# A change to a kernel

A Trainium2 kernel in raw Bass. Each change is traced through the code before it is run; then its result is given, and at the end why.

## The inputs

From the reference program:

~~~python
kernel_name = 'mk_xattn_ffn_d1_seqx_r4_76f07a'
~~~

The reference program's inputs, by name, type and shape:

~~~text
x: float32 [4, 1024, 256]
ctx_1024: float32 [4, 77, 256]
L0_xattn_Wq: float32 [256, 256]
L0_xattn_bq: float32 [256]
L0_xattn_Wk: float32 [256, 16]
L0_xattn_bk: float32 [16]
L0_xattn_Wv: float32 [256, 16]
L0_xattn_bv: float32 [16]
L0_xattn_Wo: float32 [256, 256]
L0_xattn_bo: float32 [256]
L0_ffn_W1: float32 [256, 1024]
L0_ffn_b1: float32 [1024]
L0_ffn_W2: float32 [1024, 256]
L0_ffn_b2: float32 [256]
~~~

## The kernel

This version passes the check below. Parts that the changes do not touch are left out, as marked.

~~~python
import concourse.bass as bass
from concourse import mybir
from contextlib import ExitStack
F32 = mybir.dt.float32
F32R = mybir.dt.float32r
ALU = mybir.AluOpType
ACT = mybir.ActivationFunctionType
AX = mybir.AxisListType
P = 128
NB, SEQ, D = 4, 1024, 256
KEYS = 77
HEADS, DH = 16, 16
FF = 1024
BLK = 512
NT = BLK // P
NBLK = NB * SEQ // BLK
BLK_PER_B = SEQ // BLK
KC = D // P
FC = FF // P
HH = P // DH
HALVES = HEADS // HH
GH = HH // 2
SROW = HH * KEYS
GROUPS = HEADS // GH
GD = GH * DH
GROW = GH * KEYS
PC = -(-SROW // P)
PW = PC * P
PAIRS = 3
UNITS = HALVES * NT
# ... lines 31 to 36 stand in the diff
    out_blk = out.rearrange("b (c t p) d -> (b c) p t d", t=NT, p=P)
    stack = ExitStack()
    def sb(name, shape, dt=F32):
        return stack.enter_context(nc.sbuf_tensor(name, shape, dt))
    def sem(name):
        return stack.enter_context(nc.semaphore(name))
    def f(ap):
        return ap.bitcast(F32)
    with stack:
        ident = sb("ident", [P, P])
        wq = sb("wq", [P, 2, KC, D], F32R)
        wo = sb("wo", [P, 2, KC, D], F32R)
        w1 = sb("w1", [P, 2, KC, FF], F32R)
        w2 = sb("w2", [P, 2, FC, D], F32R)
        bq_sb = sb("bq_sb", [GD, GROUPS])
        b1_sb = sb("b1_sb", [P, FC])
        bk_sb = sb("bk_sb", [P, 1])
        bo_bc = sb("bo_bc", [P, D])
        b2_bc = sb("b2_bc", [P, D])
        bv_bc = sb("bv_bc", [KEYS, DH])
        eps_sb = sb("eps_sb", [P, 1])
        k_rep = sb("k_rep", [P, 2, NB * KEYS])
        v_rows = sb("v_rows", [P, PC, 2, NB, DH])
        p_mask = sb("p_mask", [P, HH])
        k_mask = sb("k_mask", [P, GH])
        v_mask = sb("v_mask", [P, 2, PAIRS, GH])
        k_cur = sb("k_cur", [P, 2, GH, KEYS], F32R)
        v_cur = sb("v_cur", [P, 2, PAIRS, 2, P], F32R)
        x_sb = sb("x_sb", [P, NT, D])
        xb = sb("xb", [P, NT, D])
        xn = sb("xn", [P, NT, D])
        xnT = sb("xnT", [P, 2, KC, BLK], F32R)
        qT = sb("qT", [P, GROUPS, BLK], F32R)
        s_sub = sb("s_sub", [P, 2, PW])
        e_f = sb("e_f", [P, 2, PW])
        pT = sb("pT", [P, 2, HALVES, PC, BLK], F32R)
        att = sb("att", [P, HALVES, BLK])
        attT = sb("attT", [P, 2, HALVES, BLK], F32R)
        smax = sb("smax", [P, 2, HH])
        x2 = sb("x2", [P, NT, D])
        x2b = sb("x2b", [P, NT, D])
        xn2 = sb("xn2", [P, NT, D])
        x2nT = sb("x2nT", [P, 2, KC, BLK], F32R)
        h_f = sb("h_f", [P, 2, BLK])
        st = [sb(f"st{n}", [P, NT, 6]) for n in (1, 2)]
        mv = [sb(f"mv{n}", [P, NT, 2]) for n in (1, 2)]
        nmean = [sb(f"nmean{n}", [P, NT]) for n in (1, 2)]
        lnv = [sb(f"lnv{n}", [P, NT]) for n in (1, 2)]
        rstd = [sb(f"rstd{n}", [P, NT]) for n in (1, 2)]
        y2 = [sb(f"y2_{n}", [P, NT]) for n in (1, 2)]
# ... lines 87 to 92 stand in the diff
            w1_raw = tmp("w1_raw", [P, KC, FF])
            w2_raw = tmp("w2_raw", [P, FC, D])
            wo_raw = tmp("wo_raw", [P, KC, D])
            wq_raw = tmp("wq_raw", [P, KC, D])
            ctx_sb = tmp("ctx_sb", [KEYS, NB, D])
            ctxT = tmp("ctxT", [P, KC, NB * KEYS])
            wk_raw = tmp("wk_raw", [P, KC, DH])
            wk_rep = tmp("wk_rep", [P, KC, HH, DH])
            wv_sb = tmp("wv_sb", [P, KC, DH])
            v_f = tmp("v_f", [KEYS, NB, DH])
            v_all = tmp("v_all", [KEYS, 2, NB, DH])
        hT = sb("hT", [P, 2, FC, BLK], F32R)
        sel = x2b[0:KEYS, :, :].rearrange("k t d -> k (t d)")[:, 0:PW]
        s_ps = stack.enter_context(nc.psum_tensor("s_ps", [P, 4, 512], F32))
        t_ps = stack.enter_context(nc.psum_tensor("t_ps", [P, 2, 512], F32))
        g_ps = stack.enter_context(nc.psum_tensor("g_ps", [P, 2, 512], F32))
        t_flat = t_ps[:, :, :].rearrange("p a b -> p (a b)")
        kv_loaded, wk_loaded = sem("kv_loaded"), sem("wk_loaded")
        kv_bias_loaded, bias_loaded, ffn_bias_loaded = sem("kv_bias_loaded"), sem("bias_loaded"), sem("ffn_bias_loaded")
        wq_loaded, wo_loaded = sem("wq_loaded"), sem("wo_loaded")
# ... lines 113 to 119 stand in the diff
        lnv_done = [sem(f"lnv{n}_done") for n in (1, 2)]
        rstd_done = [sem(f"rstd{n}_done") for n in (1, 2)]
        refined = [sem(f"refined{n}") for n in (1, 2)]
        xn_done, xn2_done = sem("xn_done"), sem("xn2_done")
        xb_done, x2b_done = sem("xb_done"), sem("x2b_done")
        xnT_ps, xnT_hi, xnT_lo = sem("xnT_ps"), sem("xnT_hi"), sem("xnT_lo")
# ... lines 126 to 137 stand in the diff
                      w1[:, LO, c, h * 512:(h + 1) * 512], w1_loaded) for c in range(KC) for h in range(2)]
        w2_pieces = [(w2_raw[:, c:c + 2, :], w2[:, HI, c:c + 2, :], w2[:, LO, c:c + 2, :], w2_loaded)
                     for c in range(0, FC, 2)]
        pieces = w1_pieces + w2_pieces
        assert len(pieces) == UNITS
# ... lines 143 to 148 stand in the diff
            eng.dma_start(wq_raw[:, :, :], Wq.rearrange("(c p) n -> p c n", p=P)).then_inc(wq_loaded, 16)
            for h in range(HH):
                eng.dma_start(bk_sb[h * DH:(h + 1) * DH, :], bk.rearrange("(d a) -> d a", a=1)).then_inc(kv_bias_loaded, 16)
            eng.dma_start(bv_bc[:, :], bv.partition_broadcast(KEYS)).then_inc(kv_bias_loaded, 16)
            eng.dma_start(bq_sb[:, :], bq.rearrange("(g p) -> p g", p=GD), allow_slow_non_contiguous=True).then_inc(bias_loaded, 16)
            eng.dma_start(bo_bc[:, :], bo.partition_broadcast(P)).then_inc(bias_loaded, 16)
            eng.dma_start(wo_raw[:, :, :], Wo.rearrange("(c p) n -> p c n", p=P)).then_inc(wo_loaded, 16)
            eng.dma_start(w1_raw[:, :, :], W1.rearrange("(c p) n -> p c n", p=P)).then_inc(w1_loaded, 16)
            eng.dma_start(w2_raw[:, :, :], W2.rearrange("(c p) n -> p c n", p=P)).then_inc(w2_loaded, 16)
            eng.dma_start(b1_sb[:, :], b1.rearrange("(m p) -> p m", p=P), allow_slow_non_contiguous=True).then_inc(ffn_bias_loaded, 16)
            eng.dma_start(b2_bc[:, :], b2.partition_broadcast(P)).then_inc(ffn_bias_loaded, 16)
# ... lines 160 to 167 stand in the diff
            load_next(0)
            load_next(1)
            store(0)
            with eng.Fori(2, NBLK - 1) as i:
# ... lines 172 to 179 stand in the diff
                n = len(steps) * len(PASSES)
                j = 0
                for s in steps:
                    for a, b in PASSES:
# ... lines 184 to 195 stand in the diff
                        lambda b, c: xnT[:, b, c, :], range(KC)).then_inc(q_ps, 1)
            def scores(u):
                hf, t = divmod(u, NT)
                for j in range(2):
                    for a in (HI, LO):
                        last = nc.tensor.matmul(s_ps[:, 2 * (u % 2) + j, 0:GROW],
                                                qT[:, 2 * hf + j, t * P:(t + 1) * P],
                                                k_cur[:, a, :, :].rearrange("p h k -> p (h k)"),
                                                start=(a == HI), stop=(a == LO))
                last.then_inc(score_ps, 1)
# ... lines 206 to 226 stand in the diff
                    eng.wait_ge(sub_done, 8 * i + k + 1)
                    if k >= 1:
                        eng.wait_ge(e_done, 8 * i + k)
                    for c in range(PC):
                        last = nc.tensor.transpose(t_flat[:, c * P:(c + 1) * P],
                                                   s_sub[:, k % 2, c * P:(c + 1) * P], ident[:, :])
                    last.then_inc(subT_ps, 1)
                    if k + 2 < UNITS:
                        scores(k + 2)
                eng.wait_ge(v_ready, i + 1)
# ... lines 237 to 251 stand in the diff
                    eng.wait_ge(xnT_lo, 2 * (i + 2))
                eng.wait_ge(att_lo, 2 * (i + 1))
                for tp in range(2):
                    for t in (2 * tp, 2 * tp + 1):
                        last = mm3(t_ps[:, tp, (t % 2) * D:(t % 2 + 1) * D],
                                   lambda a, c: attT[:, a, c, t * P:(t + 1) * P],
                                   lambda b, c: wo[:, b, c, :], range(KC))
                    last.then_inc(o_ps, 1)
# ... lines 260 to 282 stand in the diff
            last.then_inc(setup_pe, 1)
            for b in range(NB):
                for c in range(KC):
                    last = nc.tensor.matmul(s_ps[0:KEYS, 3, b * DH:(b + 1) * DH],
# ... lines 287 to 298 stand in the diff
                                        sel[:, c * P:(c + 1) * P],
                                        v_all[:, :, :, :].rearrange("k a b d -> k (a b d)"),
                                        start=True, stop=True)
            last.then_inc(setup_pe, 1)
            eng.wait_ge(q_lo, GROUPS)
            eng.wait_ge(k_ready, 1)
# ... lines 305 to 321 stand in the diff
            eng.dma_start(wk_raw[:, :, :], Wk.rearrange("(c p) n -> p c n", p=P)).then_inc(wk_loaded, 16)
            eng.dma_start(wv_sb[:, :, :], Wv.rearrange("(c p) n -> p c n", p=P)).then_inc(wk_loaded, 16)
            eng.preload_act_table_set("natural_log_exp_and_others")
            def inv_std(n, i):
                eng.wait_ge(nmean_done[n], i + 1)
                nc.scalar.activation(lnv[n][:, :], mv[n][:, :, 1], ACT.Ln, bias=eps_sb[:, :]).then_inc(lnv_done[n], 1)
                eng.wait_ge(lnv_done[n], i + 1)
                nc.scalar.activation(rstd[n][:, :], lnv[n][:, :], ACT.Exp, scale=-0.5).then_inc(rstd_done[n], 1)
            def rows_high(dst, ps_done, done, i):
                for c in range(KC):
                    eng.wait_ge(ps_done, 2 * i + c + 1)
                    nc.scalar.activation(dst[:, HI, c, :], t_ps[:, c, :], ACT.Copy).then_inc(done, 1)
            def query_high(i, m):
                eng.wait_ge(q_ps, 2 * i + m + 1)
                for j in range(2):
                    nc.scalar.activation(qT[0:GD, 2 * m + j, :], s_ps[j * GD:(j + 1) * GD, m, :], ACT.Identity,
# ... lines 338 to 345 stand in the diff
                                     bias=b1_sb[:, k:k + 1]).then_inc(hf_done, 1)
            def step(i, ffn, more):
                for k in range(UNITS):
                    if ffn:
                        hidden(i - 1, k)
                    hf, t = divmod(k, NT)
                    eng.wait_ge(subT_ps, 8 * i + k + 1)
                    src = t_flat[:, 0:PW].rearrange("p (c t) -> p c t", t=P)
# ... lines 354 to 360 stand in the diff
                        raw, high, _, loaded = pieces[k]
                        eng.wait_ge(loaded, 16)
                        nc.scalar.activation(high, raw, ACT.Copy).then_inc(w_hi, 1)
                if more:
                    inv_std(0, i + 1)
                for g in range(4):
                    num, den = group_part(g)
                    hf = g // 2
                    eng.wait_ge(pv_ps, 4 * i + g + 1)
                    nc.scalar.activation(att[num, hf, :], s_ps[den, g, :], ACT.Ln).then_inc(log_done, 1)
                    eng.wait_ge(log_done, 4 * i + g + 1)
                    nc.scalar.activation(att[num, hf, :], att[num, hf, :], ACT.Exp, scale=-1.0).then_inc(inv_done, 1)
                    if g == 2:
                        att_high(i, 0)
                if more:
                    rows_high(xnT, xnT_ps, xnT_hi, i + 1)
                att_high(i, 1)
                if more:
                    query_high(i + 1, 0)
                    inv_std(1, i)
                    query_high(i + 1, 1)
                else:
                    inv_std(1, i)
                rows_high(x2nT, x2nT_ps, x2nT_hi, i)
            def att_high(i, hf):
                eng.wait_ge(att_done, 4 * i + 2 * hf + 2)
# ... lines 387 to 393 stand in the diff
            nc.scalar.activation(k_rep[:, HI, :].bitcast(F32R), s_ps[:, 2, 0:NB * KEYS], ACT.Identity,
                                 bias=bk_sb[:, :]).then_inc(setup_act, 1)
            eng.wait_ge(wq_loaded, 16)
            nc.scalar.activation(wq[:, HI, :, :], wq_raw[:, :, :], ACT.Copy).then_inc(w_hi, 1)
            rows_high(xnT, xnT_ps, xnT_hi, 0)
            eng.wait_ge(wo_loaded, 16)
            nc.scalar.activation(wo[:, HI, :, :], wo_raw[:, :, :], ACT.Copy).then_inc(w_hi, 1)
# ... lines 401 to 403 left out
            step(0, False, True)
            eng.wait_ge(ffn_bias_loaded, 32)
            step(1, True, True)
            with eng.Fori(2, NBLK - 1) as i:
                step(i, True, True)
            step(NBLK - 1, True, False)
            for k in range(FC):
                hidden(NBLK - 1, k)
        @block.vector
        def _(eng):
            def stats(n, src, i, tiles):
                for t in tiles:
                    nc.vector.bn_stats(st[n][:, t, :], src[:, t, :]).then_inc(stats_done[n], 1)
            def moments(n, i):
                for t in range(NT):
                    nc.vector.bn_aggr(mv[n][:, t, :], st[n][:, t, :]).then_inc(aggr_done[n], 1)
                eng.wait_ge(aggr_done[n], 4 * (i + 1))
                nc.vector.tensor_scalar(nmean[n][:, :], mv[n][:, :, 0], -1.0, None, ALU.mult).then_inc(nmean_done[n], 1)
            def normed(n, dst, src, done, i):
                eng.wait_ge(rstd_done[n], i + 1)
                nc.vector.tensor_tensor(y2[n][:, :], rstd[n][:, :], rstd[n][:, :], ALU.mult).then_inc(refined[n], 1)
                eng.wait_ge(refined[n], 4 * i + 1)
                nc.vector.scalar_tensor_tensor(vy2[n][:, :], mv[n][:, :, 1], EPS, y2[n][:, :],
                                               ALU.add, ALU.mult).then_inc(refined[n], 1)
                eng.wait_ge(refined[n], 4 * i + 2)
                nc.vector.tensor_scalar(corr[n][:, :], vy2[n][:, :], -0.5, 1.5, ALU.mult, ALU.add).then_inc(refined[n], 1)
                eng.wait_ge(refined[n], 4 * i + 3)
                nc.vector.tensor_tensor(istd[n][:, :], rstd[n][:, :], corr[n][:, :], ALU.mult).then_inc(refined[n], 1)
                eng.wait_ge(refined[n], 4 * i + 4)
                for t in range(NT):
                    nc.vector.tensor_scalar(dst[:, t, :], src[:, t, :], nmean[n][:, t:t + 1],
                                            istd[n][:, t:t + 1], ALU.add, ALU.mult).then_inc(done, 1)
            def rows_low(dst, high_done, done, i):
                for c in range(KC):
                    eng.wait_ge(high_done, 2 * i + c + 1)
                    nc.vector.tensor_tensor(dst[:, LO, c, :], t_ps[:, c, :], f(dst[:, HI, c, :]),
                                            ALU.subtract).then_inc(done, 1)
            def query_low(i, m):
                for j in range(2):
                    g = 2 * m + j
                    eng.wait_ge(q_hi, GROUPS * i + g + 1)
                    nc.vector.scalar_tensor_tensor(qT[GD:P, g, :], s_ps[j * GD:(j + 1) * GD, m, :],
# ... lines 446 to 451 stand in the diff
                                        e_f[:, k % 2, :].rearrange("p (c t) -> p c t", t=P),
                                        f(pT[:, HI, hf, :, t * P:(t + 1) * P]), ALU.subtract).then_inc(p_lo, 1)
            def att_low(i, hf):
                eng.wait_ge(att_hi, 2 * i + hf + 1)
# ... lines 456 to 476 stand in the diff
                        eng.wait_ge(subT_ps, 8 * i + k - 1)
                    eng.wait_ge(max_done, 8 * i + k + 1)
# ... lines 479 to 496 stand in the diff
                    num, _ = group_part(g)
                    eng.wait_ge(inv_done, 4 * i + g + 1)
                    nc.vector.tensor_tensor(att[num, g // 2, :], s_ps[num, g, :], att[num, g // 2, :],
                                            ALU.mult).then_inc(att_done, 1)
                    if g == 2:
                        att_low(i, 0)
                if more:
# ... lines 504 to 534 stand in the diff
            moments(0, 0)
            normed(0, xn, x_sb, xn_done, 0)
            eng.wait_ge(kv_bias_loaded, 16 * (HH + 1))
# ... lines 538 to 546 stand in the diff
            nc.vector.scalar_tensor_tensor(k_rep[:, LO, :].bitcast(F32R), s_ps[:, 2, 0:NB * KEYS], bk_sb[:, :],
                                           k_rep[:, HI, :], ALU.add, ALU.subtract).then_inc(setup_dve, 1)
            eng.wait_ge(w_hi, 1)
            nc.vector.tensor_tensor(wq[:, LO, :, :], wq_raw[:, :, :], f(wq[:, HI, :, :]),
                                    ALU.subtract).then_inc(w_lo, 1)
            rows_low(xnT, xnT_hi, xnT_lo, 0)
            eng.wait_ge(w_hi, 2)
            nc.vector.tensor_tensor(wo[:, LO, :, :], wo_raw[:, :, :], f(wo[:, HI, :, :]),
                                    ALU.subtract).then_inc(w_lo, 1)
            eng.wait_ge(bias_loaded, 32)
            query_low(0, 0)
            query_low(0, 1)
            eng.wait_ge(setup_pe, 4)
            nc.vector.tensor_copy(v_rows[:, 0:4, :, :, :].rearrange("p c a b d -> p (c a b d)"),
# ... lines 561 to 573 stand in the diff
                return nc.gpsimd.tensor_tensor(dst[:, :, :], src[:, :, :],
                                               row[:, :].unsqueeze(1).broadcast_to([P, NT, D]), ALU.add)
            def keys(i):
                b = i // BLK_PER_B
                for a in (HI, LO):
                    last = nc.gpsimd.tensor_tensor(
                        k_cur[:, a, :, :], k_rep[:, a, bass.ds(b * KEYS, KEYS)].unsqueeze(1).broadcast_to([P, GH, KEYS]),
                        k_mask[:, :].unsqueeze(2).broadcast_to([P, GH, KEYS]), ALU.mult)
                last.then_inc(k_ready, 1)
            def values(i):
                b = i // BLK_PER_B
                for gg in range(2):
                    num, _ = group_part(gg)
                    for a in (HI, LO):
                        last = nc.gpsimd.tensor_tensor(
                            v_cur[:, gg, :, a, num].rearrange("p j (h d) -> p j h d", d=DH),
                            v_rows[:, 2 * gg:2 * gg + PAIRS, a, bass.ds(b, 1), :].broadcast_to([P, PAIRS, GH, DH]),
                            v_mask[:, gg, :, :].unsqueeze(3).broadcast_to([P, PAIRS, GH, DH]), ALU.mult)
# ... lines 592 to 609 stand in the diff
                    eng.wait_ge(pv_ps, 4 * (i + 1))
                    values(i + 1)
# ... lines 612 to 617 stand in the diff
                                    base=0, pattern=[[-1, P]], channel_multiplier=1).then_inc(setup_pool, 1)
            nc.gpsimd.memset(sel[:, SROW:PW], 0.0)
# ... lines 620 to 625 stand in the diff
            nc.gpsimd.affine_select(out=p_mask[:, :], in_=p_mask[:, :], compare_op=ALU.is_ge, fill=0.0,
                                    base=0, pattern=[[-DH, HH]], channel_multiplier=1).then_inc(setup_pool, 1)
            row = [[2 * P - GROW, 2], [P, PAIRS], [-KEYS, GH]]
            nc.gpsimd.affine_select(out=v_mask[:, :, :, :], in_=v_mask[:, :, :, :], compare_op=ALU.is_ge, fill=0.0,
                                    base=0, pattern=row, channel_multiplier=1).then_inc(setup_pool, 1)
            eng.wait_ge(setup_pool, 6)
            nc.gpsimd.affine_select(out=p_mask[:, :], in_=p_mask[:, :], compare_op=ALU.is_ge, fill=0.0,
                                    base=DH - 1, pattern=[[DH, HH]], channel_multiplier=-1).then_inc(setup_pool, 1)
# ... lines 634 to 637 left out
            nc.gpsimd.tensor_tensor(k_mask[:, :], p_mask[:, 0:GH], p_mask[:, GH:HH], ALU.add).then_inc(setup_pool, 1)
            for gg in range(2):
                _, den = group_part(gg)
                for a in (HI, LO):
                    dst = v_cur[:, gg, :, a, den].rearrange("p j (h d) -> p j h d", d=DH)
# ... lines 643 to 654 stand in the diff
            step(1, True, True, False)
# ... lines 656 to 665 stand in the diff
    import numpy as _np
    import concourse.bacc as _bacc
    from concourse import mybir as _mybir
    from concourse.bass_utils import run_bass_kernel_spmd as _run
    nc = _bacc.Bacc("TRN2", target_bir_lowering=False, num_devices=1)
# ... lines 671 to 675 left out
    out = nc.dram_tensor("out_dram", (NB, SEQ, D), F32, kind="ExternalOutput").ap()
# ... lines 677 to 679 left out
~~~

## The check

Each version is built for the chip and then run in the instruction-level simulator with its race detector on. The run must end, and the outputs must be finite and agree with the reference within bounds. A version can fail by a data race, a semaphore race, a deadlock, NaN or inf, wrong values, a read of memory that it has not written, or a refusal by the build. The simulator fills memory that was never written with NaN and refuses most reads of bytes that still belong to an earlier tile.

## Change 1, to the kernel above

~~~diff
--- before.py
+++ after.py
@@ -31,6 +31,10 @@
 SCALE = float(DH) ** -0.5
 EPS = 1e-5
 HI, LO = 0, 1
+POOL_UNITS = (1, 3, 5)
+STAT_UNITS = (1, 3, 5, 6)
+POOL_HIDDEN = (3, 6)
+WARM = (9, 5, 6)
 PASSES = ((HI, HI), (LO, HI), (HI, LO))
 def xattn_ffn(nc, x, ctx, Wq, bq, Wk, bk, Wv, bv, Wo, bo, W1, b1, W2, b2, out):
     x_blk = x.rearrange("b (c t p) d -> (b c) p t d", t=NT, p=P)
@@ -87,6 +91,7 @@
         vy2 = [sb(f"vy2_{n}", [P, NT]) for n in (1, 2)]
         corr = [sb(f"corr{n}", [P, NT]) for n in (1, 2)]
         istd = [sb(f"istd{n}", [P, NT]) for n in (1, 2)]
+        count2 = sb("count2", [P, NT])
         with ExitStack() as early:
             def tmp(name, shape):
                 return early.enter_context(nc.sbuf_tensor(name, shape, F32))
@@ -113,7 +118,8 @@
         w1_loaded, w2_loaded = sem("w1_loaded"), sem("w2_loaded")
         x_loaded, out_stored = sem("x_loaded"), sem("out_stored")
         setup_pool, setup_dve, setup_act, setup_pe = (sem(f"setup_{e}") for e in ("pool", "dve", "act", "pe"))
-        w_hi, w_lo = sem("w_hi"), sem("w_lo")
+        wk_repeated = sem("wk_repeated")
+        w_hi, w_lo, w_lo_pool = sem("w_hi"), sem("w_lo"), sem("w_lo_pool")
         stats_done = [sem(f"stats{n}_done") for n in (1, 2)]
         aggr_done = [sem(f"aggr{n}_done") for n in (1, 2)]
         nmean_done = [sem(f"nmean{n}_done") for n in (1, 2)]
@@ -126,12 +132,14 @@
         q_ps, q_hi, q_lo = sem("q_ps"), sem("q_hi"), sem("q_lo")
         k_ready, v_ready = sem("k_ready"), sem("v_ready")
         score_ps, max_done, sub_done = sem("score_ps"), sem("max_done"), sem("sub_done")
-        subT_ps, p_hi, e_done, p_lo = sem("subT_ps"), sem("p_hi"), sem("e_done"), sem("p_lo")
+        subT_ps, p_hi, e_done = sem("subT_ps"), sem("p_hi"), sem("e_done")
+        p_lo, p_lo_pool = sem("p_lo"), sem("p_lo_pool")
         pv_ps, log_done, inv_done, att_done = sem("pv_ps"), sem("log_done"), sem("inv_done"), sem("att_done")
         att_hi, att_lo = sem("att_hi"), sem("att_lo")
         o_ps, x2_done = sem("o_ps"), sem("x2_done")
         x2nT_ps, x2nT_hi, x2nT_lo = sem("x2nT_ps"), sem("x2nT_hi"), sem("x2nT_lo")
         h_ps, h_hi, hf_done, h_lo = sem("h_ps"), sem("h_hi"), sem("hf_done"), sem("h_lo")
+        h_hi_pool = sem("h_hi_pool")
         y_ps, out_done = sem("y_ps"), sem("out_done")
         block = stack.enter_context(nc.Block())
         w1_pieces = [(w1_raw[:, c, h * 512:(h + 1) * 512], w1[:, HI, c, h * 512:(h + 1) * 512],
@@ -143,6 +151,11 @@
         def group_part(g):
             a = (g % 2) * 64
             return slice(a, a + 64), slice(64 - a, 128 - a)
+        def prob_low_done(i, k):
+            before = [u for u in POOL_UNITS if u < k]
+            if k in POOL_UNITS:
+                return p_lo_pool, len(POOL_UNITS) * i + len(before) + 1
+            return p_lo, (UNITS - len(POOL_UNITS)) * i + k - len(before) + 1
         @block.sync
         def _(eng):
             eng.dma_start(x_sb[:, :, :], x_blk[0]).then_inc(x_loaded, 16)
@@ -160,8 +173,8 @@
             def load_next(i):
                 eng.wait_ge(xb_done, i + 1)
                 eng.dma_start(x_sb[:, :, :], x_blk[i + 1]).then_inc(x_loaded, 16)
-            def store(i):
-                for tp in range(2):
+            def store(i, pairs=range(2)):
+                for tp in pairs:
                     eng.wait_ge(out_done, 2 * i + tp + 1)
                     eng.dma_start(out_blk[i][:, 2 * tp:2 * tp + 2, :],
                                   x2b[:, 2 * tp:2 * tp + 2, :]).then_inc(out_stored, 16)
@@ -172,8 +185,11 @@
                 load_next(i)
                 store(i - 1)
             store(NBLK - 2)
-            store(NBLK - 1)
-            eng.wait_ge(out_stored, 32 * NBLK)
+            store(NBLK - 1, [0])
+            for t in range(2, NT):
+                eng.wait_ge(out_done, 2 * (NBLK - 1) + t)
+                eng.dma_start(out_blk[NBLK - 1][:, t, :], x2b[:, t, :]).then_inc(out_stored, 16)
+            eng.wait_ge(out_stored, 32 * NBLK + 16)
         @block.tensor
         def _(eng):
             def mm3(o, lhs, rhs, steps):
@@ -184,12 +200,14 @@
                         last = nc.tensor.matmul(o, lhs(a, s), rhs(b, s), start=(j == 0), stop=(j == n - 1))
                         j += 1
                 return last
-            def transpose_rows(src, done):
-                for c in range(KC):
-                    for t in range(NT):
-                        last = nc.tensor.transpose(t_ps[:, c, t * P:(t + 1) * P],
-                                                   src[:, t, c * P:(c + 1) * P], ident[:, :])
-                    last.then_inc(done, 1)
+            def transpose_rows(src, src_done, done, i):
+                for t in range(NT):
+                    eng.wait_ge(src_done, 4 * i + t + 1)
+                    for c in range(KC):
+                        tr = nc.tensor.transpose(t_ps[:, c, t * P:(t + 1) * P],
+                                                 src[:, t, c * P:(c + 1) * P], ident[:, :])
+                        if t == NT - 1:
+                            tr.then_inc(done, 1)
             def queries():
                 for m in range(KC):
                     mm3(s_ps[:, m, :], lambda a, c: wq[:, a, c, m * P:(m + 1) * P],
@@ -206,21 +224,22 @@
             def ffn_in(k):
                 mm3(g_ps[:, k % 2, :], lambda a, c: w1[:, a, c, k * P:(k + 1) * P],
                     lambda b, c: x2nT[:, b, c, :], range(KC)).then_inc(h_ps, 1)
-            def ffn_out(tp, ps=g_ps, waits=None):
-                def hidden_rows(a, k, t):
-                    if waits is not None and t == 2 * tp and a == HI:
+            def ffn_out(t, ps=g_ps, waits=None):
+                def hidden_rows(a, k):
+                    if waits is not None and a == HI:
                         eng.wait_ge(h_lo, waits + k + 1)
                     return hT[:, a, k, t * P:(t + 1) * P]
-                for t in (2 * tp, 2 * tp + 1):
-                    last = mm3(ps[:, tp, (t % 2) * D:(t % 2 + 1) * D],
-                               lambda a, k: hidden_rows(a, k, t),
-                               lambda b, k: w2[:, b, k, :], range(FC))
-                last.then_inc(y_ps, 1)
-            def step(i, ffn, more):
+                mm3(ps[:, t // 2, (t % 2) * D:(t % 2 + 1) * D], hidden_rows,
+                    lambda b, k: w2[:, b, k, :], range(FC)).then_inc(y_ps, 1)
+            def step(i, ffn, more, ffn_before=True):
                 if ffn:
                     eng.wait_ge(x2nT_lo, 2 * i)
+                    if not ffn_before:
+                        eng.wait_ge(w_lo_pool, len(pieces))
                 for k in range(UNITS):
                     if ffn:
+                        if k == 1 and ffn_before:
+                            eng.wait_ge(out_done, 2 * (i - 1))
                         if k >= 2:
                             eng.wait_ge(hf_done, 8 * (i - 1) + k - 1)
                         ffn_in(k)
@@ -237,15 +256,17 @@
                 for g in range(4):
                     hf, gg = divmod(g, 2)
                     if gg == 0:
-                        eng.wait_ge(p_lo, 8 * i + NT * (hf + 1))
+                        for last_unit in (max(u for u in range(NT * (hf + 1)) if (u in POOL_UNITS) == pool)
+                                          for pool in (False, True)):
+                            eng.wait_ge(*prob_low_done(i, last_unit))
                     mm3(s_ps[:, g, :], lambda a, j: v_cur[:, gg, j, a, :],
                         lambda b, j: pT[:, b, hf, 2 * gg + j, :], range(PAIRS)).then_inc(pv_ps, 1)
                 if more:
-                    eng.wait_ge(xn_done, 4 * (i + 2))
-                    transpose_rows(xn, xnT_ps)
+                    transpose_rows(xn, xn_done, xnT_ps, i + 1)
                 if ffn:
                     eng.wait_ge(h_lo, 8 * i)
                     ffn_out(0)
+                    ffn_out(1)
                 if not ffn:
                     eng.wait_ge(w_lo, 2)
                 if more:
@@ -260,23 +281,31 @@
                 if more:
                     queries()
                 if ffn:
-                    ffn_out(1)
-                eng.wait_ge(xn2_done, 4 * (i + 1))
-                transpose_rows(xn2, x2nT_ps)
+                    ffn_out(2)
+                transpose_rows(xn2, xn2_done, x2nT_ps, i)
                 if more:
                     eng.wait_ge(q_lo, GROUPS * (i + 2))
                     eng.wait_ge(k_ready, i + 2)
                     scores(0)
+                if ffn:
+                    ffn_out(3)
+                if more:
                     scores(1)
+            def keep_warm(n):
+                for _ in range(n):
+                    nc.tensor.matmul(g_ps[:, 1, 0:P], ident[:, :], ident[:, :], start=True, stop=True)
             eng.wait_ge(setup_pool, 2)
+            keep_warm(WARM[0])
             eng.wait_ge(kv_loaded, 16)
             for c in range(KC):
                 for b in range(NB):
                     last = nc.tensor.transpose(s_ps[:, c, b * KEYS:(b + 1) * KEYS],
                                                ctx_sb[:, b, c * P:(c + 1) * P], ident[0:KEYS, 0:KEYS])
             last.then_inc(setup_pe, 1)
+            keep_warm(WARM[1])
             eng.wait_ge(setup_act, 1)
-            eng.wait_ge(setup_dve, 2)
+            eng.wait_ge(setup_dve, 1)
+            eng.wait_ge(wk_repeated, 1)
             for c in range(KC):
                 last = nc.tensor.matmul(s_ps[:, 2, 0:NB * KEYS], wk_rep[:, c, :, :].rearrange("p h d -> p (h d)"),
                                         ctxT[:, c, :], start=(c == 0), stop=(c == KC - 1))
@@ -287,12 +316,12 @@
                                             ctxT[:, c, b * KEYS:(b + 1) * KEYS], wv_sb[:, c, :],
                                             start=(c == 0), stop=(c == KC - 1))
             last.then_inc(setup_pe, 1)
-            eng.wait_ge(xn_done, 4)
-            transpose_rows(xn, xnT_ps)
+            transpose_rows(xn, xn_done, xnT_ps, 0)
+            keep_warm(WARM[2])
             eng.wait_ge(xnT_lo, 2)
             eng.wait_ge(w_lo, 1)
             queries()
-            eng.wait_ge(setup_dve, 5)
+            eng.wait_ge(setup_dve, 4)
             eng.wait_ge(setup_pool, 4)
             for c in range(PC):
                 last = nc.tensor.matmul(g_ps[:, c // 4, (c % 4) * P:(c % 4 + 1) * P],
@@ -305,17 +334,20 @@
             scores(0)
             scores(1)
             step(0, False, True)
-            step(1, True, True)
+            step(1, True, True, False)
             with eng.Fori(2, NBLK - 1) as i:
                 step(i, True, True)
             step(NBLK - 1, True, False)
             eng.wait_ge(x2nT_lo, 2 * NBLK)
             for k in range(FC):
+                if k == 1:
+                    eng.wait_ge(out_done, 2 * (NBLK - 1))
                 if k >= 2:
                     eng.wait_ge(hf_done, 8 * (NBLK - 1) + k - 1)
                 ffn_in(k)
             ffn_out(0, t_ps, 8 * (NBLK - 1))
-            ffn_out(1, t_ps)
+            for t in range(1, NT):
+                ffn_out(t, t_ps)
         @block.scalar
         def _(eng):
             eng.dma_start(ctx_sb[:, :, :], ctx.rearrange("b k d -> k b d")).then_inc(kv_loaded, 16)
@@ -338,8 +370,9 @@
                                          bias=bq_sb[:, 2 * m + j:2 * m + j + 1]).then_inc(q_hi, 1)
             def hidden(i, k):
                 eng.wait_ge(h_ps, 8 * i + k + 1)
-                nc.scalar.activation(hT[:, HI, k, :], g_ps[:, k % 2, :], ACT.Relu,
-                                     bias=b1_sb[:, k:k + 1]).then_inc(h_hi, 1)
+                if k not in POOL_HIDDEN:
+                    nc.scalar.activation(hT[:, HI, k, :], g_ps[:, k % 2, :], ACT.Relu,
+                                         bias=b1_sb[:, k:k + 1]).then_inc(h_hi, 1)
                 if k >= 2:
                     eng.wait_ge(h_lo, 8 * i + k - 1)
                 nc.scalar.activation(h_f[:, k % 2, :], g_ps[:, k % 2, :], ACT.Relu,
@@ -354,7 +387,7 @@
                     nc.scalar.activation(pT[:, HI, hf, :, t * P:(t + 1) * P], src, ACT.Exp,
                                          scale=SCALE).then_inc(p_hi, 1)
                     if k >= 2:
-                        eng.wait_ge(p_lo, 8 * i + k - 1)
+                        eng.wait_ge(*prob_low_done(i, k - 2))
                     nc.scalar.activation(e_f[:, k % 2, :], t_flat[:, 0:PW], ACT.Exp,
                                          scale=SCALE).then_inc(e_done, 1)
                     if not ffn:
@@ -387,7 +420,7 @@
                 nc.scalar.activation(attT[:, HI, hf, :], att[:, hf, :], ACT.Copy).then_inc(att_hi, 1)
             eng.wait_ge(setup_pe, 1)
             nc.scalar.activation(ctxT[:, :, :], s_ps[:, 0:KC, 0:NB * KEYS], ACT.Copy).then_inc(setup_act, 1)
-            eng.wait_ge(setup_dve, 2)
+            eng.wait_ge(setup_dve, 1)
             inv_std(0, 0)
             eng.wait_ge(kv_bias_loaded, 16 * (HH + 1))
             eng.wait_ge(setup_pe, 2)
@@ -446,6 +479,8 @@
                                                    bq_sb[:, g:g + 1], f(qT[0:GD, g, :]),
                                                    ALU.add, ALU.subtract).then_inc(q_lo, 1)
             def prob_low(i, k):
+                if k in POOL_UNITS:
+                    return
                 hf, t = divmod(k, NT)
                 eng.wait_ge(e_done, 8 * i + k + 1)
                 nc.vector.tensor_tensor(pT[:, LO, hf, :, t * P:(t + 1) * P],
@@ -456,21 +491,17 @@
                 nc.vector.tensor_tensor(attT[:, LO, hf, :], att[:, hf, :], f(attT[:, HI, hf, :]),
                                         ALU.subtract).then_inc(att_lo, 1)
             def result(i, tp, ps=g_ps):
-                eng.wait_ge(y_ps, 2 * i + tp + 1)
+                eng.wait_ge(y_ps, 4 * i + 2 * tp + 2)
                 nc.vector.tensor_tensor(x2b[:, 2 * tp:2 * tp + 2, :],
                                         ps[:, tp, :].rearrange("p (t d) -> p t d", d=D),
                                         x2b[:, 2 * tp:2 * tp + 2, :], ALU.add).then_inc(out_done, 1)
-            def weight_low(k):
-                raw, high, low, _ = pieces[k]
-                eng.wait_ge(w_hi, 2 + k + 1)
-                nc.vector.tensor_tensor(low, raw, f(high), ALU.subtract).then_inc(w_lo, 1)
-            def step(i, ffn, more):
+            def step(i, ffn, more, ffn_before):
                 for k in range(UNITS):
                     eng.wait_ge(score_ps, 8 * i + k + 1)
                     s = s_ps[:, 2 * (k % 2):2 * (k % 2) + 2, 0:GROW].rearrange("p j (h k) -> p j h k", k=KEYS)
                     m = smax[:, k % 2, :].rearrange("p (j h) -> p j h", j=2)
                     nc.vector.tensor_reduce(m, s, AX.X, ALU.max).then_inc(max_done, 1)
-                    if more and k == 6:
+                    if more and k == 7:
                         eng.wait_ge(stats_done[0], 4 * (i + 2))
                     if k >= 2:
                         prob_low(i, k - 2)
@@ -479,18 +510,16 @@
                     nc.vector.tensor_tensor(s_sub[:, k % 2, 0:SROW].rearrange("p (j h k) -> p j h k", j=2, k=KEYS),
                                             s, m.unsqueeze(3).broadcast_to([P, 2, GH, KEYS]),
                                             ALU.subtract).then_inc(sub_done, 1)
-                    if more and 2 <= k < 2 + NT:
-                        if k == 2:
+                    if more and k in STAT_UNITS:
+                        if k == STAT_UNITS[0]:
                             eng.wait_ge(x_loaded, 16 * (i + 2))
-                        stats(0, x_sb, i + 1, [k - 2])
-                    if more and k == 6:
+                        stats(0, x_sb, i + 1, [STAT_UNITS.index(k)])
+                    if more and k == 7:
                         moments(0, i + 1)
-                    if not ffn and k >= 1:
-                        weight_low(k - 1)
+                    if ffn_before and k == 0:
+                        result(i - 2, 1)
                 prob_low(i, UNITS - 2)
                 prob_low(i, UNITS - 1)
-                if not ffn:
-                    weight_low(UNITS - 1)
                 if more:
                     normed(0, xn, x_sb, xn_done, i + 1)
                 for g in range(4):
@@ -504,31 +533,26 @@
                     rows_low(xnT, xnT_hi, xnT_lo, i + 1)
                 att_low(i, 1)
                 if ffn:
+                    eng.wait_ge(x2b_done, i)
                     result(i - 1, 0)
-                    eng.wait_ge(x2b_done, i)
                 for tp in range(2):
                     eng.wait_ge(o_ps, 2 * i + tp + 1)
                     nc.vector.tensor_tensor(x2[:, 2 * tp:2 * tp + 2, :],
                                             t_ps[:, tp, :].rearrange("p (t d) -> p t d", d=D),
                                             xb[:, 2 * tp:2 * tp + 2, :], ALU.add).then_inc(x2_done, 1)
-                for tp in range(2):
                     eng.wait_ge(x2_done, 2 * i + tp + 1)
                     stats(1, x2, i, (2 * tp, 2 * tp + 1))
                 eng.wait_ge(stats_done[1], 4 * (i + 1))
+                nc.vector.tensor_scalar(count2[:, :], st[1][:, :, 0], 2.0, None, ALU.mult)
+                moments(1, i)
                 if more:
                     query_low(i + 1, 0)
-                moments(1, i)
+                normed(1, xn2, x2, xn2_done, i)
                 if more:
                     query_low(i + 1, 1)
-                normed(1, xn2, x2, xn2_done, i)
-                if ffn:
-                    result(i - 1, 1)
                 rows_low(x2nT, x2nT_hi, x2nT_lo, i)
             nc.vector.memset(eps_sb[:, :], EPS)
             nc.vector.memset(s_sub[:, :, SROW:PW], 0.0).then_inc(setup_dve, 1)
-            eng.wait_ge(wk_loaded, 32)
-            nc.vector.tensor_copy(wk_rep[:, :, :, :],
-                                  wk_raw[:, :, :].unsqueeze(2).broadcast_to([P, KC, HH, DH])).then_inc(setup_dve, 1)
             eng.wait_ge(x_loaded, 16)
             stats(0, x_sb, 0, range(NT))
             eng.wait_ge(stats_done[0], 4)
@@ -538,9 +562,9 @@
             eng.wait_ge(setup_pe, 3)
             nc.vector.tensor_tensor(v_f[:, :, :], s_ps[0:KEYS, 3, 0:NB * DH].rearrange("k (b d) -> k b d", d=DH),
                                     bv_bc[:, :].unsqueeze(1).broadcast_to([KEYS, NB, DH]), ALU.add).then_inc(setup_dve, 1)
+            eng.wait_ge(setup_dve, 2)
+            nc.vector.tensor_copy(v_all[:, HI, :, :].bitcast(F32R), v_f[:, :, :]).then_inc(setup_dve, 1)
             eng.wait_ge(setup_dve, 3)
-            nc.vector.tensor_copy(v_all[:, HI, :, :].bitcast(F32R), v_f[:, :, :]).then_inc(setup_dve, 1)
-            eng.wait_ge(setup_dve, 4)
             nc.vector.tensor_tensor(v_all[:, LO, :, :].bitcast(F32R), v_f[:, :, :], v_all[:, HI, :, :],
                                     ALU.subtract).then_inc(setup_dve, 1)
             eng.wait_ge(setup_act, 2)
@@ -561,13 +585,18 @@
                                   g_ps[:, 0, :])
             nc.vector.tensor_copy(v_rows[:, 4, :, :, :].rearrange("p a b d -> p (a b d)"),
                                   g_ps[:, 1, 0:P]).then_inc(setup_dve, 1)
-            step(0, False, True)
-            step(1, True, True)
+            step(0, False, True, False)
+            step(1, True, True, False)
             with eng.Fori(2, NBLK - 1) as i:
-                step(i, True, True)
-            step(NBLK - 1, True, False)
+                step(i, True, True, True)
+            step(NBLK - 1, True, False, True)
+            result(NBLK - 2, 1)
+            eng.wait_ge(x2b_done, NBLK)
             result(NBLK - 1, 0, t_ps)
-            result(NBLK - 1, 1, t_ps)
+            for t in range(2, NT):
+                eng.wait_ge(y_ps, 4 * (NBLK - 1) + t + 1)
+                nc.vector.tensor_tensor(x2b[:, t, :], t_ps[:, 1, (t - 2) * D:(t - 1) * D], x2b[:, t, :],
+                                        ALU.add).then_inc(out_done, 1)
         @block.gpsimd
         def _(eng):
             def plus_row(dst, src, row):
@@ -592,18 +621,37 @@
                 last.then_inc(v_ready, 1)
             def hidden_low(i, k):
                 eng.wait_ge(hf_done, 8 * i + k + 1)
+                if k in POOL_HIDDEN:
+                    nc.gpsimd.tensor_tensor(hT[:, HI, k, :], h_f[:, k % 2, :], h_f[:, k % 2, :],
+                                            ALU.max).then_inc(h_hi_pool, 1)
+                    eng.wait_ge(h_hi_pool, len(POOL_HIDDEN) * i + POOL_HIDDEN.index(k) + 1)
                 nc.gpsimd.tensor_tensor(hT[:, LO, k, :], h_f[:, k % 2, :], f(hT[:, HI, k, :]),
                                         ALU.subtract).then_inc(h_lo, 1)
+            def prob_low(i, k):
+                hf, t = divmod(k, NT)
+                eng.wait_ge(e_done, 8 * i + k + 1)
+                nc.gpsimd.tensor_tensor(pT[:, LO, hf, :, t * P:(t + 1) * P],
+                                        e_f[:, k % 2, :].rearrange("p (c t) -> p c t", t=P),
+                                        f(pT[:, HI, hf, :, t * P:(t + 1) * P]), ALU.subtract).then_inc(p_lo_pool, 1)
             def x2_plus_bias(i):
                 eng.wait_ge(x2_done, 2 * (i + 1))
                 plus_row(x2b, x2, b2_bc).then_inc(x2b_done, 1)
+            def weight_low(k):
+                raw, high, low, _ = pieces[k]
+                eng.wait_ge(w_hi, 2 + k + 1)
+                nc.gpsimd.tensor_tensor(low, raw, f(high), ALU.subtract).then_inc(w_lo_pool, 1)
             def step(i, ffn, more, stored):
+                for k in range(UNITS):
+                    if ffn:
+                        hidden_low(i - 1, k)
+                    if k in POOL_UNITS:
+                        prob_low(i, k)
+                    if not ffn and k < len(w1_pieces):
+                        weight_low(k)
                 if ffn:
                     if stored:
                         eng.wait_ge(out_stored, 32 * (i - 1))
                     x2_plus_bias(i - 1)
-                    for k in range(FC):
-                        hidden_low(i - 1, k)
                 if more:
                     eng.wait_ge(score_ps, 8 * (i + 1))
                     keys(i + 1)
@@ -612,6 +660,9 @@
                     eng.wait_ge(x2_done, 2 * (i + 1))
                     eng.wait_ge(xn_done, 4 * (i + 2))
                     plus_row(xb, x_sb, bo_bc).then_inc(xb_done, 1)
+                if not ffn:
+                    for k in range(len(w1_pieces), len(pieces)):
+                        weight_low(k)
             nc.gpsimd.memset(ident[:, :], 0.0).then_inc(setup_pool, 1)
             eng.wait_ge(setup_pool, 1)
             nc.gpsimd.affine_select(out=ident[:, :], in_=ident[:, :], compare_op=ALU.not_equal, fill=1.0,
@@ -620,6 +671,9 @@
             eng.wait_ge(setup_pool, 2)
             nc.gpsimd.tensor_copy(sel[:, 0:SROW].rearrange("k (h j) -> k h j", j=KEYS),
                                   ident[0:KEYS, 0:KEYS].unsqueeze(1).broadcast_to([KEYS, HH, KEYS])).then_inc(setup_pool, 1)
+            eng.wait_ge(wk_loaded, 32)
+            nc.gpsimd.tensor_copy(wk_rep[:, :, :, :],
+                                  wk_raw[:, :, :].unsqueeze(2).broadcast_to([P, KC, HH, DH])).then_inc(wk_repeated, 1)
             nc.gpsimd.memset(p_mask[:, :], 1.0)
             nc.gpsimd.memset(v_mask[:, :, :, :], 1.0).then_inc(setup_pool, 1)
             eng.wait_ge(setup_pool, 4)
@@ -643,12 +697,12 @@
                     mask = v_mask[:, gg, :, :].unsqueeze(3).broadcast_to([P, PAIRS, GH, DH])
                     nc.gpsimd.tensor_scalar(dst, mask, 1.0 if a == HI else 0.0, 0.0, ALU.mult, ALU.add)
             eng.wait_ge(setup_pool, 9)
-            eng.wait_ge(setup_dve, 6)
+            eng.wait_ge(setup_dve, 5)
             keys(0)
             eng.wait_ge(bias_loaded, 32)
             eng.wait_ge(x_loaded, 16)
             plus_row(xb, x_sb, bo_bc).then_inc(xb_done, 1)
-            eng.wait_ge(setup_dve, 7)
+            eng.wait_ge(setup_dve, 6)
             values(0)
             step(0, False, True, False)
             eng.wait_ge(ffn_bias_loaded, 32)
@@ -656,10 +710,10 @@
             with eng.Fori(2, NBLK - 1) as i:
                 step(i, True, True, True)
             step(NBLK - 1, True, False, True)
+            for k in range(FC):
+                hidden_low(NBLK - 1, k)
             eng.wait_ge(out_stored, 32 * (NBLK - 1))
             x2_plus_bias(NBLK - 1)
-            for k in range(FC):
-                hidden_low(NBLK - 1, k)
 _INS = ["x", "ctx_1024", "L0_xattn_Wq", "L0_xattn_bq", "L0_xattn_Wk", "L0_xattn_bk", "L0_xattn_Wv",
         "L0_xattn_bv", "L0_xattn_Wo", "L0_xattn_bo", "L0_ffn_W1", "L0_ffn_b1", "L0_ffn_W2", "L0_ffn_b2"]
 def kernel(**inputs):
~~~

### Trace

1. Hunks in order.
- Constants: `POOL_UNITS`, `STAT_UNITS`, `POOL_HIDDEN`, `WARM`; new tile `count2`; new semaphores `wk_repeated`, `w_lo_pool`, `p_lo_pool`, `h_hi_pool`; helper `prob_low_done`.
- SP: the last block's second half is stored one t at a time; final wait `32 * NBLK + 16`.
- PE: transposes wait per row tile; `ffn_out` works per t and counts `y_ps` four per block; `out_done` waits guard `g_ps` bank 1; `keep_warm` writes `g_ps` bank 1; `setup_dve` is renumbered.
- ACT: skips the HI write of hidden 3 and 6; waits through `prob_low_done`.
- DVE: skips units 1, 3, 5; stats at 1, 3, 5, 6; `result(i - 2, 1)` moves to the next step; weight lows and the `wk_rep` copy leave; `count2` is written; the tail reads `t_ps` bank 1 in two parts.
- Pool: gains `prob_low`, `weight_low`, two HI writes and the `wk_rep` copy; `x2_plus_bias` moves after the hidden lows.

2. Setup counts. DVE increments `setup_dve` as memset 1, `v_f` 2, `v_all` HI 3, LO 4, `k_rep` LO 5, `v_rows` 6. Waits: ACT 1, PE 1 and 4, keys 5, values 6. All match. PE takes `wk_rep` after `wk_repeated` 1, and Pool copies after `wk_loaded` 32. `keep_warm` reads `ident` after `setup_pool` 2.

3. Space. P-row bytes with `hT` come to about 207,450 against about 212,800; early temporaries are 29,088, under `hT`'s 32,768. `count2` adds 16 bytes. It fits with about 5 KiB left.

4. Weight lows against `hT`, which reuses the raw weights' bytes. Pool in step 0 does pieces 0-3 in the loop and 4-7 at the end; `w_hi` reaches 3+k for piece k, as waited. Could ACT write `hT` while piece 7 is being read? PE in step 1 waits `w_lo_pool` 8 before `ffn_in(0)`, and ACT writes only after `h_ps`. That closes it.

5. Split prob lows. In step i, Pool units 1, 3, 5 give `3i+1..3i+3`; DVE units 0, 2, 4, 6, 7 give `5i+1..5i+5`. ACT at k=3 waits Pool's first, at k=4 DVE's second. PE before half 0 waits units 3 and 2; before half 1, units 5 and 7. Each covers its `e_f` slot and `pT` reads. Pool's `prob_low(i, k)` waits `e_done`, and ACT increments that after the HI exp.

6. k=3: Pool writes HI from `h_f[1]`, waits `h_hi_pool` 2i+1, then subtracts. ACT's next write of `h_f[1]`, at k=5, waits `h_lo` 4. k=6 gives 2i+2. No printed line waits `h_hi`. Pool's operands are all SBUF.

7. Moved result. PE finishes block i-2's fourth tile in step i-1, so `y_ps` is 4(i-1), which `result(i - 2, 1)` waits at k=0 of step i. Does `ffn_in(1)` overwrite bank 1 too soon? It waits `out_done` 2(i-1): for i=2 that is 2, reached by results (0,0) and (0,1). For i=1 no result exists and the wait is skipped. The tail waits 14 and gets it from `result(NBLK - 2, 1)`.

8. Loop over SP. With i=3, DVE at k=1 waits `x_loaded` 80, which needs `load_next(3)`, behind `store(1)`, which waits `out_done` 4. DVE reaches 4 at k=0 of step 3, one unit before. With i=2 the same holds with 64 and 2. Pool's `x2_plus_bias(i - 1)` waits `out_stored` 32(i-1), fed by that store. No cycle.

9. `x2b` and `x2`. `result(i - 1, 0)` now follows `x2b_done` i; `x2` is overwritten after the same wait. In the tail Pool finishes all hidden lows, waits `out_stored` 224, and gives `x2b_done` 8, which DVE waits.

10. DVE reorder at the step's end. `moments(1, i)` precedes `query_low(i + 1, 0)`; ACT runs `query_high(i + 1, 0)`, `inv_std(1, i)`, `query_high(i + 1, 1)`. PE's `queries()` needs none of the later DVE work. `count2` reads `st[1]` after `stats_done[1]`, and nobody reads it: harmless. `transpose_rows` with done on t=3 leaves both banks whole before ACT reads them; the first `xn2_done` comes after both `x2` reads of `t_ps`.

11. Tail output. `out_done` reaches 15 after pair 0, 16 after t=2, 17 after t=3; SP waits 15, 16, 17. Stores add 224 + 16 + 32 = 272 = `32 * NBLK + 16`. Counts agree.

12. Tail PSUM. PE runs `for t in range(1, NT): ffn_out(t, t_ps)`. For t=2 the destination is `t_ps[:, 1, 0:256]`; for t=3 it is `t_ps[:, 1, 256:512]`. Both are one 2 KiB bank over all 128 partitions. After t=2, `y_ps` is 28+3=31. DVE waits `4 * (NBLK - 1) + t + 1` = 31 and reads `t_ps[:, 1, 0:256]`. Does anything hold PE's t=3 matmuls until that read ends? `ffn_out(3, t_ps)` has `waits=None`, so PE goes straight on with 24 matmuls. Nothing orders the two.

13. Could DVE be forced later by another wait? `x2b_done` 8 depends on Pool's last low and one 1024-element add, which overlaps PE's tiles 0 and 1. Tiles 2 and 3 are 24 matmuls each, so DVE most likely stands at the wait when 31 arrives and reads while tile 3 is written. The bytes differ, so values would be right. The Trainium skill's PSUM page says a TensorE write and a VectorE read in the same bank and quadrant collide even at disjoint columns, and asks for guarding by bank.

14. The steady path avoids this: `result` waits `4 * i + 2 * tp + 2`, both tiles of the bank. The 64-partition parts of `s_ps` lie in different quadrants. The tail is the only such overlap found.

15. Weighing. Semaphore counts, buffer reuse and progress all close. What remains is the unordered PE write against the DVE read in `t_ps` bank 1 during the last block, a bank conflict if the race detector works by bank, and invisible if it compares only bytes. The forecast is a data race by bank conflict, with real doubt about the detector's granularity.

Verdict before the run: it fails with a data race (chance of passing: 47 in 100).

### Result

The version was refused by the build.

~~~text
AssertionError: tensor_tensor on nc.gpsimd: max with in0 dt.float32, in1 dt.float32 and out dt.float32r has no Pool-engine datapath: with a floating-point out the Pool engine runs only pow, or add, subtract and mult on floating-point inputs (neuron-cc: NCC_IBIR766 "the Pool engine only supports pow/add/subtract/mult for float TensorTensor", or NCC_IXCG966 / NCC_IXCG083 when in0 is a 32- or 64-bit integer); use nc.vector.tensor_tensor
  line 600, in xattn_ffn: @block.gpsimd
  line 709, in _: step(1, True, True, False)
  line 646, in step: hidden_low(i - 1, k)
  line 625, in hidden_low: nc.gpsimd.tensor_tensor(hT[:, HI, k, :], h_f[:, k % 2, :], h_f[:, k % 2, :],
~~~

## Trying a fix

The build refuses a Pool `tensor_tensor` with `ALU.max`: both inputs are `dt.float32`, the output is `dt.float32r`, and a floating-point output there admits only pow, add, subtract or mult. Line 625 is the new branch of `hidden_low`, taken for k in `POOL_HIDDEN`; the trace of calls reaches it at line 646 from `step(1, True, True, False)` at line 709. Step 0 has `ffn` False, so step 1 is the first to build it. The change brought the call in to round `h_f` into `hT` HI; max of a value with itself only copies. A repair can supply the same rounded copy on Pool, with the same increment of `h_hi_pool`. Multiplying by 1.0 and adding 0.0 in `tensor_scalar` does so, the form that already fills `v_cur`, also F32R. The other new Pool `tensor_tensor` calls subtract, so they need no mending.

~~~diff
--- before.py
+++ after.py
@@ -623,6 +623,6 @@
                 eng.wait_ge(hf_done, 8 * i + k + 1)
                 if k in POOL_HIDDEN:
-                    nc.gpsimd.tensor_tensor(hT[:, HI, k, :], h_f[:, k % 2, :], h_f[:, k % 2, :],
-                                            ALU.max).then_inc(h_hi_pool, 1)
+                    nc.gpsimd.tensor_scalar(hT[:, HI, k, :], h_f[:, k % 2, :], 1.0, 0.0,
+                                            ALU.mult, ALU.add).then_inc(h_hi_pool, 1)
                     eng.wait_ge(h_hi_pool, len(POOL_HIDDEN) * i + POOL_HIDDEN.index(k) + 1)
                 nc.gpsimd.tensor_tensor(hT[:, LO, k, :], h_f[:, k % 2, :], f(hT[:, HI, k, :]),
~~~

The patched call uses an accepted Pool form with an F32R output, keeps both operands in SBUF, and leaves every count and byte total as it was. `h_f` comes from Relu and is finite, so times 1.0 plus 0.0 keeps its value before rounding. The main doubt was hidden by the refusal: DVE reads tile 2 of `t_ps` bank 1 while PE may write tile 3, which a detector working by bank would report. Chance of passing: 62 in 100.

The patched version failed with a data race.

~~~text
PsumBankConflict: PSUM bank conflict (core 0): DVE READ(t_ps) and the earlier PE WRITE(t_ps) both use PSUM bank 5, partitions 0-31, and nothing orders them: the earlier instruction is PE instruction #2470 and engine DVE is only synchronized with PE instructions through #2451. Two engines may not access one 2048-byte PSUM bank within the same 32-partition quadrant at the same time, reads included and whether or not their bytes overlap (here partitions 0-127 on PE and 0-127 on DVE): the bank is one single-ported RAM per partition and the hardware does not arbitrate. On trn2 the NEFF runs to completion and NRT reports TRAINIUM_NC_ERROR_TYPE_PSUM_COLLISION (NRT_EXEC_COMPLETED_WITH_ERR, code 1004), a colliding read can return corrupted data and a colliding Activation or DVE write is mostly dropped; measured for every pairing of a PE write, an Activation read or write and a DVE read or write in one block, clean across quadrants and across banks. Order the two with a semaphore wait, or put them on different banks. (neuron-cc's scheduler fences such pairs, in a pass concourse does not run; T
~~~

### A second try, on top of the first

The refusal by the build is gone, so the first cause and patch stand; the run now shows a fault that it had hidden, the one named in trace steps 12 and 13. With four banks in `s_ps`, bank 5 is `t_ps[:, 1]`. DVE waits `y_ps` 31, the end of tile 2, and reads columns 0 to 255. PE goes straight on with tile 3 into columns 256 to 511, with no wait; #2470 is 19 past #2451, so likely one of its 24 matmuls. The change's per-tile tail read sets this off. A repair must separate the banks or order the pair. Tile 3 in `g_ps[:, 1]` keeps the overlap: PE has already waited `out_done` 14 and the last `h_lo`, so its readers are finished. The message is cut after "T". Other `result` calls wait for both tiles of their bank.

~~~diff
--- before.py
+++ after.py
@@ -348,5 +348,5 @@
             ffn_out(0, t_ps, 8 * (NBLK - 1))
             for t in range(1, NT):
-                ffn_out(t, t_ps)
+                ffn_out(t, t_ps if t < NT - 1 else g_ps)
         @block.scalar
         def _(eng):
@@ -596,5 +596,6 @@
             for t in range(2, NT):
                 eng.wait_ge(y_ps, 4 * (NBLK - 1) + t + 1)
-                nc.vector.tensor_tensor(x2b[:, t, :], t_ps[:, 1, (t - 2) * D:(t - 1) * D], x2b[:, t, :],
+                ps = t_ps if t < NT - 1 else g_ps
+                nc.vector.tensor_tensor(x2b[:, t, :], ps[:, 1, (t - 2) * D:(t - 1) * D], x2b[:, t, :],
                                         ALU.add).then_inc(out_done, 1)
         @block.gpsimd
~~~

Tile 2 stays in bank 5 and tile 3 goes to bank 7, so the DVE read and the PE writes share no bank. Writer and reader choose the same tensor and columns 256 to 511, and `y_ps`, `out_done` and memory totals do not change. The new risk is reuse of `g_ps[:, 1]`: the last result is covered by `out_done` 14, the last hidden reads by `h_lo` through Pool. A further hidden fault late in the run remains possible. Chance of passing: 88 in 100.

The patched version passed the check.

The run confirms both repairs together, in the simulator; the patched version was not run on a chip. The second patch cures the bank conflict: DVE reads tile 2 in `t_ps[:, 1]` while PE fills tile 3 in `g_ps[:, 1]`. It adds no wait and gives up neither the overlap nor the per-tile stores. The pass does not prove the `tensor_scalar` copy best among the permitted forms. No other printed place needs the same mending.

## Why change 1 failed

Two rules decide the case. The first comes from the build's message: a floating-point `tensor_tensor` on Pool is limited to four operations. Before the change ACT wrote every `hT` HI unit with `activation`, so Pool's calls stayed within them.

The second is in the skill's PSUM page: two engines must be kept apart by bank and quadrant, not by bytes. Before the change `y_ps` rose once per pair of tiles, so DVE read a bank only after PE had filled both halves.

On a chip. The build refuses this version, so no program exists and nothing reaches a chip.

The trace in hindsight. Step 6 went wrong. It settled the semaphores of the added instruction and closed legality with "Pool's operands are all SBUF". That checks memory only; the operation `ALU.max` was assumed legal. Every other printed `nc.gpsimd.tensor_tensor` uses `ALU.add`, `ALU.subtract` or `ALU.mult`, so max was the one new operation on that engine and should have been questioned.

The GPSIMD page of the Trainium skill names max among elementwise work to be given to VectorE because Pool is slower at it, which is milder than the message. The exact limit came from the builder.

Steps 12 and 13 found a real fault, and the run after the first try bore them out: the detector works by bank and quadrant, which settles the doubt in step 15. Step 13 goes too far in one clause, "so values would be right": the message warns that a colliding read can return corrupted data even when the bytes do not overlap. Step 15 says that only the bank conflict remains, and so misses the refusal. The conflict was not the first failure, because the refusal came while the program was still being built. The patched version removes both faults.

To carry over. When a change puts a floating-point `tensor_tensor` on the Pool engine, check the ALU operation against the builder's list (pow, add, subtract, mult) as well as the operands' memory and dtypes. When a change splits a PSUM read into smaller parts, check that every access to the same bank and quadrant by another engine is ordered with each part, or move one of the two to another bank or quadrant.
